# A change to a kernel

A Trainium2 kernel in raw Bass. Each change is traced through the code before it is run; then its result is given, and at the end why.

## The inputs

The reference program's inputs, by name, type and shape:

~~~text
x: float32 [2, 64, 1024]
ctx_4096: float32 [2, 1024, 1024]
L0_xattn_x1_scale: float32 [1]
L0_xattn_x1_zp: float32 [1]
L0_xattn_x2_scale: float32 [1]
L0_xattn_x2_zp: float32 [1]
L0_attn_in_proj_w: float32 [18560, 1024]
L0_attn_conv_w: float32 [10240, 1, 4]
L0_attn_conv_b: float32 [10240]
L0_attn_dt_bias: float32 [128]
L0_attn_A_log: float32 [128]
L0_attn_D: float32 [128]
L0_attn_norm_w: float32 [8192]
L0_attn_out_proj_w: float32 [1024, 8192]
L0_ffn_base_W: float32 [1024, 1024]
L0_ffn_router_W: float32 [8, 1024]
L0_ffn_lora_A: float32 [8, 1024, 16]
L0_ffn_lora_B: float32 [8, 16, 1024]
L1_xattn_W_lin1: float32 [128, 512]
L1_xattn_b_lin1: float32 [128]
L1_xattn_W_lin2: float32 [128, 512]
L1_xattn_b_lin2: float32 [128]
L1_xattn_W_conv1: float32 [64, 128]
L1_xattn_W_conv2: float32 [128, 128]
L1_xattn_W_conv3: float32 [64, 256]
L1_attn_weight: float32 [1024, 1024]
L1_attn_mask: int32 [1024, 1024]
L1_ffn_w12: float32 [2048, 1024]
L1_ffn_b12: float32 [2048]
L1_ffn_w3: float32 [1024, 1024]
L1_ffn_b3: float32 [1024]
~~~

## The kernel

This version passes the check below. Parts that the changes do not touch are left out, as marked.

~~~python
from contextlib import ExitStack
import concourse.bass as bass
from concourse import mybir
F32 = mybir.dt.float32
F16 = mybir.dt.float16
BF16 = mybir.dt.bfloat16
I32 = mybir.dt.int32
ALU = mybir.AluOpType
ACT = mybir.ActivationFunctionType
AX = mybir.AxisListType.X
P = 128
B, L, D = 2, 64, 1024
T = B * L
KC = D // P
HALF = 512
EPS = 1e-5
ROUND = 12582912.0
QMID = 128.0
QMAX = 255.0
NH, HD, NG, NS, CK = 128, 64, 8, 128, 4
DIN = NH * HD
GH = NH // NG
GB = DIN // NG // P
NBLK = DIN // P
NE, RANK = 8, 16
ER = NE * RANK
N = 1024
C = 64
NM = 4
WIN = 10
NHEAD = 4
CH = C // NHEAD
NT = N // P
BITS = 10
def fcopy(ap, dims, offset=0):
    return bass.AP(tensor=ap.tensor, offset=ap.offset + offset, ap=[list(ap.ap[0])] + [list(d) for d in dims])
class Kit:
    def __init__(self, nc, ctx):
        self.nc, self.ctx = nc, ctx
    def sb(self, name, shape, dt, ctx=None):
        return (ctx or self.ctx).enter_context(self.nc.sbuf_tensor(name, shape, dt))
    def sem(self, name):
        return self.ctx.enter_context(self.nc.semaphore(name))
class Norm:
    def __init__(self, k, nth):
        self.stat, self.std, self.turned, self.copied = k.norm_stat, k.norm_std, k.norm_turned, k.norm_copied
        self.stats = lambda count: 5 * nth + count
        self.stds = nth + 1
        self.turns = lambda count: 2 * nth - 2 + count
        self.copies = 2 * nth
def norm_vector(nc, v, k, n):
    for i in range(2):
        nc.vector.bn_stats(k.bn[:, i, :], k.x[:, i * HALF:(i + 1) * HALF]).then_inc(n.stat, 1)
    v.wait_ge(n.stat, n.stats(2))
    nc.vector.bn_aggr(k.mv[:, :], k.bn[:, :, :]).then_inc(n.stat, 1)
    v.wait_ge(n.std, n.stds)
    nc.vector.reciprocal(k.rstd[:, :], k.std[:, :]).then_inc(n.stat, 1)
    v.wait_ge(n.stat, n.stats(4))
    nc.vector.tensor_scalar(k.h[:, :], k.x[:, :], k.mv[:, 0:1], k.rstd[:, 0:1], ALU.subtract, ALU.mult).then_inc(n.stat, 1)
def norm_scalar(nc, act, k, n):
    act.wait_ge(n.stat, n.stats(3))
    nc.scalar.activation(k.std[:, :], k.mv[:, 1:2], ACT.Sqrt, bias=k.eps[:, 0:1]).then_inc(n.std, 1)
def norm_tensor(nc, pe, k, n, banks=(0, 1)):
    pe.wait_ge(n.stat, n.stats(5))
    for i in range(2):
        for j in range(4):
            c = 4 * i + j
            mm = nc.tensor.transpose(k.ps[:, banks[i], j * P:(j + 1) * P], k.h[:, c * P:(c + 1) * P], k.ident[:, :])
        mm.then_inc(n.turned, 1)
def norm_copy_scalar(nc, act, k, n, banks=(0, 1)):
    act.wait_ge(n.turned, n.turns(1))
    nc.scalar.copy(k.hT[:, 0:4, :], k.ps[:, banks[0], :].rearrange("p (c t) -> p c t", t=P)).then_inc(n.copied, 1)
def norm_copy_vector(nc, v, k, n, banks=(0, 1)):
    v.wait_ge(n.turned, n.turns(2))
    nc.vector.tensor_copy(k.hT[:, 4:8, :], k.ps[:, banks[1], :].rearrange("p (c t) -> p c t", t=P)).then_inc(n.copied, 1)
def stage_quantised_product(nc, k, dr):
    CHUNKS, BUFS, KPC = 8, 4, 2
    with ExitStack() as ctx:
# ... lines 79 to 84 left out
        sc = k.sb("scales", [P, 4], F32, ctx)
# ... lines 86 to 98 left out
        s_ct = k.sem("q_coords_turned")
# ... lines 100 to 183 left out
        def _(act):
# ... lines 185 to 192 left out
            for c in range(CHUNKS):
                buf = cbuf[:, c % BUFS]
                act.wait_ge(s_ctx[c % BUFS], 16 * (c // BUFS + 1))
                nc.scalar.activation(buf, buf, ACT.Identity, bias=sc[:, 3:4], scale=rec[:, 1:2]).then_inc(s_aff, 1)
        @block.tensor
        def _(pe):
            pe.wait_ge(s_const, 3)
            pe.wait_ge(s_co, 32)
            nc.tensor.transpose(k.ps[:, 7, 0:B * 3 * NT], crow[:, :], k.ident[0:B * 3 * NT, 0:B * 3 * NT]).then_inc(s_ct, 1)
            pe.wait_ge(s_q1, 3)
            turned = k.ps[:, 6, :].bitcast(BF16)
# ... lines 204 to 220 left out
KEY_STEPS = 10 + 7 + (BITS - 1) * (3 * 3 + 2 * 4) + 2 + 8 + 8 + 2 + 2 + 1
SHL, SAR, SHR = ALU.logical_shift_left, ALU.arith_shift_right, ALU.logical_shift_right
AND, OR, XOR = ALU.bitwise_and, ALU.bitwise_or, ALU.bitwise_xor
class SortKeys:
    def __init__(self, nc, v, k, w, s_key, s_ext, s_allmax):
        self.nc, self.v, self.k, self.w = nc, v, k, w
        self.s_key, self.s_ext, self.s_allmax = s_key, s_ext, s_allmax
        self.done = 0
        self.flat = lambda kind, i: w.q[:, kind, i].rearrange("p v b t -> p (v b t)")
        self.xyz = k.coord[:, :].rearrange("p (b c t) -> p (b c) t", b=B, c=3)
    def link(self, ins):
        self.done += 1
        ins.then_inc(self.s_key, 1)
        self.v.wait_ge(self.s_key, self.done)
    def extremes(self):
        vec, w = self.nc.vector, self.w
        vec.tensor_reduce(w.ext[:, 0:6], self.xyz, AX, ALU.max).then_inc(self.s_ext, 1)
        vec.tensor_reduce(w.ext[:, 6:12], self.xyz, AX, ALU.min, negate=True).then_inc(self.s_ext, 1)
    def quantise(self):
        vec, w, link = self.nc.vector, self.w, self.link
# ... lines 241 to 258 left out
    def transform(self, bits):
        vec, link = self.nc.vector, self.link
        X = [self.flat(1, i) for i in range(3)]
# ... lines 262 to 273 left out
    def finish(self):
        vec, w, link = self.nc.vector, self.w, self.link
        X = [self.flat(1, i) for i in range(3)]
# ... lines 277 to 279 left out
        link(vec.scalar_tensor_tensor(out=t1, in0=X[2], scalar=1, in1=X[2], op0=SHR, op1=XOR))
# ... lines 281 to 292 left out
        link(vec.scalar_tensor_tensor(out=key, in0=axis(0), scalar=2, in1=axis(2), op0=SHL, op1=OR))
        link(vec.scalar_tensor_tensor(out=key, in0=axis(1), scalar=1, in1=key, op0=SHL, op1=OR))
        top_bit = 1 << (3 * BITS - 1)
        link(vec.tensor_scalar(w.spread[:, 0:NM * B * NT], w.key[:, :], top_bit, 1, AND, SHL))
        link(vec.scalar_tensor_tensor(out=self.k.keys[:, :].bitcast(I32), in0=w.key[:, :], scalar=top_bit,
                                      in1=w.spread[:, 0:NM * B * NT], op0=XOR, op1=OR))
# ... lines 299 to 302 left out
def stage_mixer(nc, k, dr):
    TP = L + CK - 1
    NPAR = CK + 3
    G0 = 5
    with ExitStack() as ctx:
        sb = lambda name, shape, dt=F32: k.sb(name, shape, dt, ctx)
# ... lines 309 to 312 left out
        MT = sb("MT", [P, GH, T])
# ... lines 314 to 316 left out
        BT, CT = sb("BT", [P, NG, T]), sb("CT", [P, NG, T])
# ... lines 318 to 337 left out
        sem = lambda name: k.sem(f"m_{name}")
# ... lines 339 to 353 left out
        keyd = nc.dram_tensor("keys_scratch", [NM * B, N], F32).ap()
        ps = k.ps
        def chunk(j):
            return k.ring[:, 4 * j:4 * j + 4, :]
        block = ctx.enter_context(nc.Block())
        @block.sync
        def _(sp):
# ... lines 361 to 363 left out
            def load_xg(g, q, first):
                if first:
                    sp.wait_ge(s_proj, q + 2)
                else:
                    sp.wait_ge(s_proj, 4 * g + 2 + q)
                blk = g * GB + 4 * (q % 2) + (NBLK if q < 2 else 0)
                src = dr["w_in"][bass.ds(blk, 4)] if not first else dr["w_in"][blk:blk + 4]
                sp.dma_start(chunk(q), src.rearrange("j p c -> p j c")).then_inc(k.ring_in[q], 16)
            def load_out(g, h, first):
                if first:
                    if h == 0:
                        sp.wait_ge(s_proj, 1)
                else:
                    sp.wait_ge(s_out, 2 * g - 1 + h)
                blk = g * GB + 4 * h
                src = dr["w_out"][blk:blk + 4] if first else dr["w_out"][bass.ds(blk, 4)]
                sp.dma_start(chunk(4 + h), src.rearrange("j p c -> p j c")).then_inc(k.ring_in[4 + h], 16)
            for h in range(2):
                load_out(0, h, True)
# ... lines 383 to 399 left out
        def _(pe):
            norm_tensor(nc, pe, k, n)
            pe.wait_ge(n.copied, n.copies)
            def project(c, q, blocks, slot):
                bank = q % 2
                for j in range(blocks):
                    for kc in range(KC):
                        mm = nc.tensor.matmul(ps[:, bank, j * T:(j + 1) * T], k.ring[:, slot + j, kc * P:(kc + 1) * P],
                                              k.hT[:, kc, :], start=kc == 0, stop=kc == KC - 1)
                mm.then_inc(s_proj, 1)
# ... lines 410 to 419 left out
            def out_projection(g):
                if not (isinstance(g, int) and g == 0):
                    pe.wait_ge(s_xup, 2 * g)
                for h in range(2):
                    pe.wait_ge(s_yn, 2 * g + h + 1)
                    if h:
                        pe.wait_ge(s_sq, 3 * g + 3)
                        nc.tensor.matmul(ps[:, 4, 0:1], ysq[:, 0, :], ones[:, :], start=True, stop=True).then_inc(s_var, 1)
                    pe.wait_ge(k.ring_in[4 + h], 16 * (g + 2 - h))
                    for j in range(4 * h, 4 * h + 4):
# ... lines 430 to 433 left out
            def segments(g, first):
                if first:
                    pe.wait_ge(s_dtc, 2)
                else:
                    pe.wait_ge(s_xs, 2 * g)
                pe.wait_ge(s_rhs, g + 1)
                for h in range(2):
                    mm = nc.tensor.matmul(ps[:, 2 + h, :], tri_gt[:, :], seg_rhs[:, 8 * h:8 * h + 8, :], start=True, stop=True)
                mm.then_inc(s_seg, 1)
# ... lines 443 to 493 left out
            def pad(bank, half):
                for b in range(B):
                    ins = nc.scalar.copy(xpad[:, 4 * half:4 * half + 4, b, CK - 1:TP],
                                         ps[:, bank, :].rearrange("p (j t) -> p j t", t=T)[:, :, b * L:(b + 1) * L])
                ins.then_inc(s_evac, 1)
            def silu(dst, half, c):
                act.wait_ge(s_cv, 16 * c)
                nc.scalar.activation(dst, xc[:, 4 * half:4 * half + 4, :], ACT.Silu).then_inc(s_silu, 1)
# ... lines 502 to 510 left out
            def after_out(g):
                act.wait_ge(s_var, g + 1)
                nc.scalar.activation(gstd[:, :], ps[:, 4, 0:1], ACT.Sqrt, bias=k.eps[:, 0:1], scale=1.0 / (GB * P)).then_inc(s_std, 1)
            def decays(g, first):
                act.wait_ge(s_seg, g + 1)
                if not first:
                    act.wait_ge(s_M, 2 * g)
                nc.scalar.activation(decay[:, :, :].rearrange("p h l -> p (h l)"),
                                     ps[:, 2:4, :].rearrange("p a c -> p (a c)"), ACT.Exp).then_inc(s_dec, 1)
# ... lines 520 to 552 left out
        def _(v):
# ... lines 554 to 581 left out
            def convolve(half, params, c):
                for i in range(CK):
                    tap = CK - 1 - i
                    if i:
                        v.wait_ge(s_cv, 16 * c + 4 * i)
                    for j in range(4):
                        src, dst = xpad[:, 4 * half + j, :, tap:tap + L], xc[:, 4 * half + j, :].rearrange("p (b l) -> p b l", b=B)
                        if i == 0:
                            ins = vec.tensor_scalar(dst, src, params(j, tap), params(j, CK), ALU.mult, ALU.add)
                        else:
                            ins = vec.scalar_tensor_tensor(out=dst, in0=src, scalar=params(j, tap), in1=dst, op0=ALU.mult, op1=ALU.add)
                        ins.then_inc(s_cv, 1)
# ... lines 594 to 627 left out
            def after_out(g, first=False):
                v.wait_ge(s_std, g + 1)
                vec.reciprocal(grs[:, :], gstd[:, :]).then_inc(s_rs, 1)
                v.wait_ge(s_rs, g + 1)
                v.wait_ge(s_out, 2 * g + 2)
                if not (isinstance(g, int) and g == 0):
                    v.wait_ge(s_xup, 2 * g)
                for c in range(2):
                    cols = slice(c * HALF, (c + 1) * HALF)
                    vec.scalar_tensor_tensor(out=k.x[:, cols], in0=ps[:, 6 + c, :], scalar=grs[:, 0:1], in1=k.x[:, cols],
                                             op0=ALU.mult, op1=ALU.add).then_inc(s_xup, 1)
            def group(g, first):
# ... lines 640 to 656 left out
                for b in range(B):
                    tok = slice(b * L, (b + 1) * L)
                    vec.tensor_tensor(MT[tok, :, b * L:(b + 1) * L], decay[tok, :, :],
                                      fcopy(gm[tok, bass.ds(g, 1), :], [[0, GH], [1, L]]), ALU.mult).then_inc(s_M, 1)
                if first:
                    keys.transform(range(BITS - 3, BITS - 6, -1))
                for h in range(2):
                    v.wait_ge(s_xT, 2 * g + h + 1)
                    vec.tensor_tensor(xs[:, h * HALF:(h + 1) * HALF].rearrange("p (a d) -> p a d", d=HD),
                                      ps[:, 2 + h, :].rearrange("p (a d) -> p a d", d=HD),
                                      fcopy(dt_tok[:, bass.ds(g * GH + 8 * h, 8)], [[1, 8], [0, HD]]), ALU.mult).then_inc(s_xs, 1)
                if not first:
                    rank(g - 1)
# ... lines 670 to 685 left out
        def _(pool):
# ... lines 687 to 707 left out
            def scaled_steps(g, first):
                if first:
                    pool.wait_ge(s_dtc, 2)
                else:
                    pool.wait_ge(s_seg, g)
                gp.tensor_tensor(seg_rhs[:, :, :], fcopy(adt_tok[:, bass.ds(g * GH, GH)], [[1, GH], [0, L]]),
                                 fcopy(tri_le[:, :], [[0, GH], [1, L]]), ALU.mult).then_inc(s_rhs, 1)
            def load_keys(g, first):
                if not first:
                    pool.wait_ge(s_rk, 25 * g + 1)
                    pool.wait_ge(s_msum, g)
                row = keyd[bass.ds(g, 1), :]
                pool.dma_start(krow[:, :], bass.AP(tensor=row.tensor, offset=row.offset, ap=[[0, P], [1, N]])).then_inc(s_krow, 16)
                pool.dma_start(mchunk[:, :], dr["mask_t"][bass.ds(g * P, P), :]).then_inc(s_mch, 16)
# ... lines 722 to 752 left out
def stage_lora_experts(nc, k):
    SCALING = 2.0
    with ExitStack() as ctx:
        sb = lambda name, shape, dt=F32: k.sb(name, shape, dt, ctx)
        prob, nmax, esum, ersum = sb("prob", [P, NE]), sb("nmax", [P, 1]), sb("esum", [P, 1]), sb("ersum", [P, 1])
        gt, eq, before = sb("gt", [P, NE, NE]), sb("eq", [P, NE, NE]), sb("before", [P, NE, NE])
        place, wsel = sb("place", [P, NE]), sb("wsel", [P, NE])
        mid, midT = sb("mid", [P, ER]), sb("midT", [P, T])
        sem = lambda name: k.sem(f"e_{name}")
# ... lines 762 to 764 left out
        ps = k.ps
# ... lines 766 to 786 left out
        def _(act):
            norm_scalar(nc, act, k, n)
            norm_copy_scalar(nc, act, k, n)
            act.wait_ge(s_r, 1)
            nc.scalar.activation(prob[:, :], ps[:, 2, ER:ER + NE], ACT.Exp, bias=nmax[:, 0:1], accum_out=esum[:, 0:1]).then_inc(s_exp, 1)
            act.wait_ge(s_mt, 1)
            nc.scalar.copy(midT[:, :], ps[:, 5, 0:P]).then_inc(s_mc, 1)
        @block.vector
        def _(v):
# ... lines 796 to 799 left out
            def link(ins):
                done[0] += 1
                ins.then_inc(s_r, 1)
                v.wait_ge(s_r, done[0])
# ... lines 804 to 821 left out
            vec.tensor_tensor(mid[:, :].rearrange("p (e r) -> p e r", e=NE), ps[:, 2, 0:ER].rearrange("p (e r) -> p e r", e=NE),
                              fcopy(wsel[:, :], [[1, NE], [0, RANK]]), ALU.mult).then_inc(s_r, 1)
            v.wait_ge(s_out, 1)
            for c in range(2):
# ... lines 826 to 829 left out
        def _(pool):
            nc.gpsimd.memset(before[:, :, :], 1.0).then_inc(s_c, 1)
            pool.wait_ge(s_c, 1)
            nc.gpsimd.affine_select(out=before[:, :, :], in_=before[:, :, :], compare_op=ALU.is_gt, fill=0.0, base=0,
                                    pattern=[[1, NE], [-1, NE]], channel_multiplier=0).then_inc(s_c, 1)
def stage_sparse_linear_and_ffn(nc, k, dr, out):
    MB = D // P
    with ExitStack() as ctx:
        sb = lambda name, shape, dt=F32: k.sb(name, shape, dt, ctx)
# ... lines 839 to 841 left out
        sem = lambda name: k.sem(f"f_{name}")
# ... lines 843 to 846 left out
        ps = k.ps
        block = ctx.enter_context(nc.Block())
        @block.sync
        def _(sp):
            sp.dma_start(b12[:, :], dr["b12"]).then_inc(s_b, 16)
            sp.dma_start(b3[:, :], dr["L1_ffn_b3"].rearrange("(a d) -> a d", a=1)).then_inc(s_b, 16)
            for i in range(4):
                for half in range(2):
                    blk = half * MB + 2 * i
                    sp.dma_start(w12[:, blk:blk + 2, :], dr["w12"][blk:blk + 2].rearrange("j p c -> p j c")).then_inc(s_w12[i], 16)
            for c in range(2):
                sp.wait_ge(s_fin, c + 1)
                sp.dma_start(out.rearrange("b l d -> (b l) d")[:, c * HALF:(c + 1) * HALF], k.x[:, c * HALF:(c + 1) * HALF]).then_inc(s_store, 16)
            sp.wait_ge(s_store, 32)
        @block.gpsimd
        def _(pool):
            nc.gpsimd.memset(ones_row[:, :], 1.0).then_inc(s_c, 1)
# ... lines 864 to 897 left out
        def _(act):
            norm_scalar(nc, act, k, n5)
            norm_copy_scalar(nc, act, k, n5)
            norm_scalar(nc, act, k, n6)
            norm_copy_scalar(nc, act, k, n6)
            act.wait_ge(s_b, 32)
            for j in range(MB):
                act.wait_ge(s_up, 2 * j + 1)
                nc.scalar.activation(gate[:, j, :], ps[:, 2 + j % 2, 0:T], ACT.Silu, bias=b12[:, j:j + 1]).then_inc(s_gate, 1)
# ... lines 907 to 927 left out
STEP, TRIO = 24, 3
STEPS = -(-N // STEP)
LEAD = WIN // 2
ROWS = TRIO * WIN
COLS = STEP * WIN
LASTN = N - LEAD - (STEPS - 1) * STEP + LEAD
REG = LASTN - LEAD
SLOTS = 2 * B * 2
FAR = -2.0 ** 100
S_BANK = (0, 5)
PERMS = 4
class Cloud:
    def __init__(self, k, ctx):
        sb = lambda name, shape, dt=F32: k.sb(name, shape, dt, ctx)
        self.iota = sb("iota", [P, N], F16)
        self.perm = sb("perm", [P, PERMS, N], BF16)
        self.spl = sb("split", [P, 3, NT, P], BF16)
        self.f16, self.fc = sb("f16", [P, N], F16), sb("fc", [P, N])
        self.fsg = sb("sorted_rows", [P, NT, 2 * P])
        self.W = N + WIN - 1 - LEAD
        self.fsT = sb("sortedT", [P, 4, self.W])
        self.pre = sb("first_windows", [P, 4, LEAD, WIN])
        self.fTr = sb("centreT", [P, 4, N])
        self.fcl = sb("fc_last", [P, STEP])
        self.X = [sb(f"X{u}", [P, 4, STEP // TRIO * 32], F16) for u in range(2)]
        self.S = [sb(f"S{u}", [P, 2 * SLOTS, ROWS]) for u in range(2)]
        self.mx = [sb(f"mx{u}", [P, 2 * SLOTS]) for u in range(2)]
        self.den = [sb(f"den{u}", [P, 2 * SLOTS]) for u in range(2)]
        self.PP = [sb(f"PP{u}", [P, 2 * SLOTS, 32, 2], F16) for u in range(2)]
        self.PT = [sb(f"PT{u}", [P, 2 * SLOTS, 4, 32, 2], F16) for u in range(2)]
        self.PC = sb("P_turned", [P, 2 * SLOTS, 32, 2], F16)
        self.XR = [sb(f"XR{u}", [P, SLOTS, P], F16) for u in range(2)]
        self.OT = [sb(f"OT{u}", [P, 2, B, COLS]) for u in range(2)]
        self.step_sems = [k.sem(f"c_{i}") for i in ("X", "scores", "max", "shifted", "exp", "den", "P", "P_high", "P_low", "P_turned", "P_placed",
                                                    "X_turned", "X_rows", "PV", "O", "H", "reduced")]
        self.order_sems = [k.sem(f"c_{i}") for i in ("split", "f16", "weight_products", "weights_made", "centre_turned", "centre_copied", "perm",
                                                     "ordered", "rows", "sorted_turned", "sorted_copied", "windows")]
        self.rows_u, self.cols_v = sb("mask_rows", [32, P], BF16), sb("mask_cols", [32, SLOTS, ROWS], BF16)
        self.stats = sb("stats", [P, B, STEPS, 6])
        self.mvb, self.stdb, self.rsb, self.cb = sb("mvb", [P, B, 2]), sb("stdb", [P, B]), sb("rsb", [P, B]), sb("cb", [P, 1])
        self.f1, self.f2 = sb("f1", [P, N]), sb("f2", [P, B, N])
        self.lin_n, self.lin_c = sb("lin_n", [P, 2, P]), sb("lin_c", [P, NM, P])
        self.sel = sb("repeats", [P, 4, P])
        self.conv, self.blin = sb("conv_t", [P, P]), sb("b_lin", [P, 1])
        self.WN, self.WC = sb("WN", [P, 2, B, P]), sb("WC", [P, B, P])
def stage_cloud_layer(nc, k, dr, c, layer):
    O = C * layer
    nb = 1 if layer == 1 else B
    with ExitStack() as ctx:
        sem = lambda name: k.sem(f"c{layer}_{name}")
        s_w, s_c, s_sel, s_c0 = sem("weights_in"), sem("const"), sem("repeats"), sem("const0")
        s_turn, s_hT = (k.norm_turned, k.norm_copied) if layer == 1 else (sem("turned"), sem("hT"))
        s_spl, s_f16, s_wp, s_wc, s_ct, s_cc, s_perm, s_ord, s_row, s_st, s_sc, s_fs = c.order_sems
        spl0, f160, wp0, wc0, ct0, cc0, perm0, ord0, row0, st0, sc0, fs0 = ((layer - 1) * i for i in (
            5, 2, 1, 2 * B + 1, 8, 8, B * NM * NT, B * NM * NT, B * NM, 8, 8, 2 * LEAD))
        (s_X, s_S, s_max, s_sub, s_E, s_den, s_P, s_hi, s_lo, s_turned, s_PT, s_xt, s_XR, s_PV, s_O, s_H, s_red) = c.step_sems
        t0 = STEPS * (layer - 1)
        s_end, s_std = sem("end"), sem("std")
        n = Norm(k, 3) if layer == 1 else None
        turns, hT_done = (n.turns, n.copies) if n else (lambda count: count, 2)
        src = k.h if layer == 1 else c.f1
        ps = k.ps
        xt = ps[:, 2, :].bitcast(F16)
        block = ctx.enter_context(nc.Block())
        def walk(eng, body, tail):
            for it in range(4):
                body(it, it % 2)
            with eng.Fori(2, (STEPS - 1) // 2 - 1) as pair:
                for u in range(2):
                    body(pair * 2 + u, u)
            for it in range(STEPS - 3, STEPS):
                body(it, it % 2)
            tail()
        after = lambda it, lag: not isinstance(it, int) or it >= lag
        @block.sync
        def _(sp):
            sp.dma_start(c.lin_n[:, :, :], dr[f"lin_n{layer}"]).then_inc(s_w, 16)
            sp.dma_start(c.lin_c[:, :, :], dr[f"lin_c{layer}"]).then_inc(s_w, 16)
            sp.dma_start(c.conv[:, :], dr[f"conv_t{layer}"]).then_inc(s_w, 16)
            sp.dma_start(c.blin[:, :], dr[f"b_lin{layer}"]).then_inc(s_w, 16)
            if layer == 1:
                sp.dma_start(k.wt[:, :, :], dr["wt"]).then_inc(k.wt_in, 16)
                sp.dma_start(k.w3[:, :, :], dr["w3"]).then_inc(k.w3_in, 16)
        @block.tensor
        def _(pe):
# ... lines 1013 to 1016 left out
                    for j in range(4):
                        mm = nc.tensor.transpose(ps[:, i, j * P:(j + 1) * P], src[:, (4 * i + j) * P:(4 * i + j + 1) * P], k.ident[:, :])
                    mm.then_inc(s_turn, 1)
            pe.wait_ge(s_w, 64)
            for a in range(2):
                nc.tensor.matmul(ps[:, 6, a * O:(a + 1) * O], c.lin_n[:, a, :], c.conv[:, 0:O], start=True, stop=True)
            for m in range(NM):
                nc.tensor.matmul(ps[:, 6, 2 * O:3 * O], c.lin_c[:, m, :], c.conv[:, 0:O], start=m == 0, stop=m == NM - 1)
            nc.tensor.matmul(ps[:, 6, 3 * P:3 * P + 1], c.conv[:, :], c.blin[:, :], start=True, stop=True).then_inc(s_wp, 1)
            pe.wait_ge(s_hT, hT_done)
            if layer == 1:
                pe.wait_ge(s_sel, 4)
            for g in range(8):
                ab, half = g // 2, g % 2
                if g >= 2:
                    pe.wait_ge(s_cc, cc0 + g - 1)
                nc.tensor.matmul(ps[:, 4 + g % 2, :], c.sel[:, ab, :], src[:, half * HALF:(half + 1) * HALF], start=True, stop=True).then_inc(s_ct, 1)
            pe.wait_ge(s_spl, spl0 + 5)
            for b in range(B):
                for m in range(NM):
                    i = b * NM + m
                    if i >= 2:
                        pe.wait_ge(s_row, row0 + i - 1)
                    for t in range(NT):
                        pe.wait_ge(s_perm, perm0 + i * NT + t + 1)
                        for pt in range(NT):
                            for s in range(3):
                                mm = nc.tensor.matmul(ps[:, i % 2, pt * C:(pt + 1) * C], c.perm[:, t % PERMS, pt * P:(pt + 1) * P],
                                                      c.spl[:, s, t, b * C:(b + 1) * C], start=t + pt + s == 0,
                                                      stop=t == NT - 1 and pt == NT - 1 and s == 2)
                        mm.then_inc(s_ord, 1)
                pe.wait_ge(s_row, row0 + NM * (b + 1))
                for a in range(2):
                    for half in range(2):
                        g = (b * 2 + a) * 2 + half
                        if g >= 2:
                            pe.wait_ge(s_sc, sc0 + g - 1)
                        for j in range(4):
                            mm = nc.tensor.transpose(ps[:, 2 + half, j * P:(j + 1) * P], c.fsg[:, 4 * half + j, a * P:(a + 1) * P], k.ident[:, :])
                        mm.then_inc(s_st, 1)
            pe.wait_ge(s_cc, cc0 + 8)
            pe.wait_ge(s_sc, sc0 + 8)
            pe.wait_ge(s_wc, wc0 + 2 * B + 1)
            pe.wait_ge(s_f16, f160 + 2)
            def rows(it, u):
                if after(it, 1):
                    pe.wait_ge(s_XR, t0 + it)
                for slot in range(SLOTS):
                    ab, G = slot // 2, slot % 2
                    mm = nc.tensor.transpose(xt[:, slot * P:(slot + 1) * P], c.X[u][:, ab, G * P:(G + 1) * P], k.identh[:, :])
                mm.then_inc(s_xt, 1)
            def scores(it, u):
# ... lines 1069 to 1071 left out
                X = c.X[u]
# ... lines 1073 to 1083 left out
            def weighted_rows(it, u):
# ... lines 1085 to 1087 left out
                XR, PT = c.XR[u], c.PT[u]
# ... lines 1089 to 1115 left out
            def step(it, u):
                scores(it, u)
                if after(it, 1):
                    rows(it - 1, 1 - u)
                if after(it, 3):
                    weighted_rows(it - 3, 1 - u)
                if after(it, 4):
                    linear(it - 4, u)
            def tail():
                rows(STEPS - 1, 0)
                weighted_rows(STEPS - 3, 0)
                linear(STEPS - 4, 1)
                weighted_rows(STEPS - 2, 1)
                linear(STEPS - 3, 0)
                pe.wait_ge(s_XR, t0 + STEPS)
                weighted_rows(STEPS - 1, 0)
                linear(STEPS - 2, 1)
                linear(STEPS - 1, 0)
            walk(pe, step, tail)
        @block.scalar
        def _(act):
            sc = nc.scalar
            if layer == 1:
                norm_scalar(nc, act, k, n)
            act.wait_ge(s_turn, turns(1))
            sc.copy(k.hT[:, 0:4, :], ps[:, 0, :].rearrange("p (c t) -> p c t", t=P)).then_inc(s_hT, 1)
            act.wait_ge(s_hT, hT_done)
            sc.copy(c.spl[:, 0], k.hT[:, :, :]).then_inc(s_spl, 1)
            act.wait_ge(s_spl, spl0 + 2)
            rest = c.fsg[:, :, 0:P]
            sc.copy(c.spl[:, 1], rest).then_inc(s_spl, 1)
            act.wait_ge(s_spl, spl0 + 4)
            sc.copy(c.spl[:, 2], rest).then_inc(s_spl, 1)
            for g in range(8):
                act.wait_ge(s_ct, ct0 + g + 1)
                sc.copy(c.fTr[:, g // 2, g % 2 * HALF:(g % 2 + 1) * HALF], ps[:, 4 + g % 2, :]).then_inc(s_cc, 1)
            act.wait_ge(s_spl, spl0 + 5)
            for b in range(B):
                for m in range(NM):
                    i = b * NM + m
                    act.wait_ge(s_ord, ord0 + NT * (i + 1))
                    if b and m == 0:
                        act.wait_ge(s_st, st0 + 4)
                    sc.copy(fcopy(c.fsg[:, :, m * CH:], [[2 * P, NT], [C, NHEAD], [1, CH]]),
                            ps[:, i % 2, :].rearrange("p (t h c) -> p t h c", t=NT, h=NHEAD)).then_inc(s_row, 1)
                for a in range(2):
                    for half in range(2):
                        g = (b * 2 + a) * 2 + half
                        act.wait_ge(s_st, st0 + g + 1)
                        sc.copy(c.fsT[:, a * B + b, half * HALF:(half + 1) * HALF], ps[:, 2 + half, :]).then_inc(s_sc, 1)
            def unload(it, u):
                act.wait_ge(s_PV, t0 + it + 1)
                if after(it, 2):
                    act.wait_ge(s_H, t0 + it - 1)
                sc.copy(c.OT[u][:, :, :, :].rearrange("p a b n -> p a (b n)"), ps[:, 3:5, 0:2 * COLS]).then_inc(s_O, 1)
            def place(it, u):
                act.wait_ge(s_turned, t0 + it + 1)
                for q in (2, 3):
                    quad = slice(32 * q, 32 * q + 32)
                    ins = sc.copy(c.PT[u][quad, :, q, 0:ROWS, :], c.PC[quad, :, 0:ROWS, :])
                ins.then_inc(s_PT, 1)
            def copy_rows(it, u):
                act.wait_ge(s_xt, t0 + it + 1)
                sc.copy(c.XR[u][:, :, :].rearrange("p s d -> p (s d)"), xt).then_inc(s_XR, 1)
            def step(it, u):
                act.wait_ge(s_sub, t0 + it + 1)
                S = c.S[u][:, :, :].rearrange("p s i -> p (s i)")
                sc.activation(S, S, ACT.Exp, scale=float((NM * CH) ** -0.5)).then_inc(s_E, 1)
                if after(it, 3):
                    unload(it - 3, 1 - u)
# ... lines 1186 to 1188 left out
                if after(it, 2):
                    act.wait_ge(s_turned, t0 + it - 1)
                sc.copy(c.PP[u][:, :, 0:ROWS, 0], c.S[u][:, :, :]).then_inc(s_hi, 1)
                if after(it, 1):
                    place(it - 1, 1 - u)
            def tail():
                unload(STEPS - 3, 0)
                copy_rows(STEPS - 1, 0)
                place(STEPS - 1, 0)
                unload(STEPS - 2, 1)
                unload(STEPS - 1, 0)
            walk(act, step, tail)
            for b in range(nb):
                act.wait_ge(s_end, nb)
                sc.activation(c.stdb[:, b:b + 1], c.mvb[:, b, 1:2], ACT.Sqrt, bias=k.eps[:, 0:1]).then_inc(s_std, 1)
        @block.vector
        def _(v):
            vec = nc.vector
            if layer == 1:
                norm_vector(nc, v, k, n)
            v.wait_ge(s_turn, turns(2))
            vec.tensor_copy(k.hT[:, 4:8, :], ps[:, 1, :].rearrange("p (c t) -> p c t", t=P)).then_inc(s_hT, 1)
            v.wait_ge(s_hT, hT_done)
            rest = c.fsg[:, :, 0:P]
            v.wait_ge(s_spl, spl0 + 1)
            vec.tensor_tensor(rest, k.hT[:, :, :], c.spl[:, 0], ALU.subtract).then_inc(s_spl, 1)
            v.wait_ge(s_spl, spl0 + 3)
            vec.tensor_tensor(rest, rest, c.spl[:, 1], ALU.subtract).then_inc(s_spl, 1)
            v.wait_ge(s_c, 1)
            v.wait_ge(s_wp, wp0 + 1)
            for b in range(B):
                at = b * C if layer == 1 else 0
                vec.tensor_copy(c.WN[:, :, b, at:at + O], ps[:, 6, 0:2 * O].rearrange("p (a o) -> p a o", a=2)).then_inc(s_wc, 1)
            for b in range(B):
                rows = slice(b * C, (b + 1) * C)
                dst = c.WC[rows, 0, b * C:(b + 1) * C] if layer == 1 else c.WC[rows, b, :]
                vec.tensor_copy(dst, ps[rows, 6, 2 * O:3 * O]).then_inc(s_wc, 1)
            vec.tensor_copy(c.cb[:, :], ps[:, 6, 3 * P:3 * P + 1]).then_inc(s_wc, 1)
            v.wait_ge(s_c, 2)
            for b in range(B):
                for m in range(NM):
                    i = b * NM + m
                    for t in range(NT):
                        if i * NT + t >= PERMS:
                            v.wait_ge(s_ord, ord0 + i * NT + t + 1 - PERMS)
                        at = (m * B + b) * NT + t
                        vec.tensor_scalar(c.perm[:, t % PERMS, :], c.iota[:, :], k.rank[:, at:at + 1], None, ALU.is_equal).then_inc(s_perm, 1)
            v.wait_ge(s_sc, sc0 + 8)
            row = c.W
            ends = lambda at, dims: fcopy(c.fsT[:, 0, at:], [[row, 4]] + dims)
            vec.tensor_copy(c.fsT[:, :, N:row], ends(N - 1, [[0, row - N]])).then_inc(s_fs, 1)
            for i in range(LEAD):
                vec.tensor_copy(c.pre[:, :, i, 0:i + LEAD + 1], c.fsT[:, :, 0:i + LEAD + 1]).then_inc(s_fs, 1)
                if i < LEAD - 1:
                    vec.tensor_copy(c.pre[:, :, i, i + LEAD + 1:WIN], ends(i + LEAD, [[0, WIN - i - LEAD - 1]])).then_inc(s_fs, 1)
            v.wait_ge(s_c, 5)
            def reduce(it):
# ... lines 1246 to 1249 left out
                for b in range(nb):
                    H = ps[:, 7, b * COLS:b * COLS + cols]
# ... lines 1252 to 1261 left out
            def step(it, u):
                S = c.S[u]
# ... lines 1264 to 1269 left out
                vec.tensor_tensor(S[:, :, :].rearrange("p (r s) i -> p r s i", r=2), scores,
                                  fcopy(c.mx[u][:, :], [[SLOTS, 2], [1, SLOTS], [0, ROWS]]), ALU.subtract).then_inc(s_sub, 1)
                if after(it, 1):
                    turn(it - 1, 1 - u)
# ... lines 1274 to 1282 left out
            def turn(it, u):
                v.wait_ge(s_lo, t0 + it + 1)
                if after(it, 2):
                    v.wait_ge(s_PV, t0 + it - 1)
                turned = c.PT[u][:, :, :, :, :].rearrange("p s q i w -> p (s q i w)").bitcast(F32).rearrange("p (s q i) -> p s q i", q=4, i=32)
                for q in (0, 1):
                    quad = slice(32 * q, 32 * q + 32)
                    vec.transpose(turned[quad, :, q, :], words(c.PP[u])[quad])
            def turn_rest(it, u):
                if after(it, 1):
                    v.wait_ge(s_PT, t0 + it)
                vec.transpose(words(c.PC)[C:P], words(c.PP[u])[C:P]).then_inc(s_turned, 1)
            def tail():
                turn(STEPS - 1, 0)
                turn_rest(STEPS - 1, 0)
                for it in range(STEPS - 4, STEPS):
                    reduce(it)
            walk(v, step, tail)
            v.wait_ge(s_red, t0 + STEPS)
            for b in range(nb):
                vec.bn_aggr(c.mvb[:, b, :], c.stats[:, b, :, :].rearrange("p s w -> p (s w)")).then_inc(s_end, 1)
            done = nb
            def link(ins):
                nonlocal done
                done += 1
                ins.then_inc(s_end, 1)
                v.wait_ge(s_end, done)
# ... lines 1310 to 1318 left out
        def _(pool):
# ... lines 1320 to 1322 left out
            if layer == 1:
                gp.iota(c.iota[:, :], [[1, N]], base=0, channel_multiplier=0, allow_small_or_imprecise_dtypes=True).then_inc(s_c, 1)
                for a in range(2):
                    for b in range(B):
                        at = b * C + a * 2 * CH
                        gp.tensor_copy(c.sel[:, a * B + b, :].rearrange("p (r m c) -> p r m c", r=2, m=NM),
                                       fcopy(k.ident[:, at:], [[CH, 2], [0, NM], [1, CH]])).then_inc(s_sel, 1)
                for u in range(2):
                    gp.memset(c.X[u][:, :, :], 0.0).then_inc(s_c0, 1)
# ... lines 1332 to 1348 left out
                gp.memset(c.fcl[:, :], 0.0).then_inc(s_c, 1)
                pool.wait_ge(n.stat, n.stats(5))
            else:
                gp.memset(c.fcl[:, :], 0.0).then_inc(s_c, 1)
                gp.memset(c.X[0][:, :, :], 0.0).then_inc(s_c, 1)
            pool.wait_ge(s_c, 3)
            gp.tensor_copy(c.f16[:, :], src[:, :]).then_inc(s_f16, 1)
            pool.wait_ge(s_f16, f160 + 1)
            gp.tensor_copy(c.fc[:, :], c.f16[:, :]).then_inc(s_f16, 1)
            pool.wait_ge(s_f16, f160 + 2)
            gp.tensor_copy(c.fcl[:, 0:REG], c.fc[:, N - REG:N]).then_inc(s_c, 1)
            gp.tensor_copy(c.fcl[:, REG:LASTN], c.fc[:, 0:LEAD]).then_inc(s_c, 1)
            if layer == 2:
                pool.wait_ge(s_c, 5)
            pool.wait_ge(s_cc, cc0 + 8)
            pool.wait_ge(s_fs, fs0 + 2 * LEAD)
            def differences(it, u):
                if after(it, 2):
# ... lines 1367 to 1382 left out
            def step(it, u):
                S = c.S[u][:, :, :]
                over = lambda x: fcopy(x[:, :], [[1, 2 * SLOTS], [0, ROWS]])
                if not (isinstance(it, int) and it == STEPS - 1):
                    differences(it + 1, 1 - u)
                pool.wait_ge(s_den, 2 * t0 + it * 2 + 2)
                gp.tensor_tensor(S, S, over(c.den[u]), ALU.mult).then_inc(s_P, 1)
                pool.wait_ge(s_hi, t0 + it + 1)
                gp.tensor_tensor(c.PP[u][:, :, 0:ROWS, 1], S, c.PP[u][:, :, 0:ROWS, 0], ALU.subtract).then_inc(s_lo, 1)
            differences(0, 0)
            walk(pool, step, lambda: None)
def stage_cloud_output(nc, k, dr, c):
    with ExitStack() as ctx:
        sb = lambda name, shape, dt=F32: k.sb(name, shape, dt, ctx)
        res = c.fc
        conv_d, blocks, conv_2 = c.sel[:, 0:2, :], c.sel[:, 2, :], c.sel[:, 3, 0:C]
        flag = c.fsg[:, 0, 0:KC * 32]
        stats, mv, std, rs = sb("o_stats", [P, 2, 6]), sb("o_mv", [P, 2]), sb("o_std", [P, 1]), sb("o_rs", [P, 1])
        sem = lambda name: k.sem(f"o_{name}")
        s_c, s_z, s_w, s_h, s_st, s_std, s_x = (sem(i) for i in ("const", "zero", "weights_in", "h", "stat", "std", "x"))
        s_sum, s_flag, s_wt = sem("block_sums"), sem("flags"), sem("masked")
        ps = k.ps
        block = ctx.enter_context(nc.Block())
        @block.sync
        def _(sp):
            sp.dma_start(conv_2, dr["conv3_last"]).then_inc(s_w, 16)
            sp.wait_ge(s_z, 1)
            for b in range(B):
                rows = slice(b * C, (b + 1) * C)
                sp.dma_start(conv_d[rows, :, rows], dr["conv3_diag"]).then_inc(s_w, 16)
        @block.gpsimd
        def _(pool):
            gp = nc.gpsimd
            gp.memset(conv_d, 0.0).then_inc(s_z, 1)
            gp.memset(blocks, 0.0).then_inc(s_z, 1)
            pool.wait_ge(s_z, 2)
            for q in range(4):
                gp.memset(blocks[32 * q:32 * q + 32, 32 * q:32 * q + 32], 1.0).then_inc(s_c, 1)
            pool.wait_ge(k.wt_in, 16)
            pool.wait_ge(s_flag, 1)
            pool.wait_ge(s_c, 4)
            w = k.wt[:, :, :].rearrange("p k (n j) -> p (k n) j", j=32)
            gp.tensor_tensor(w, w, fcopy(flag, [[1, KC * 32], [0, 32]]), ALU.mult).then_inc(s_wt, 1)
            pool.wait_ge(s_wt, 1)
        @block.tensor
        def _(pe):
            pe.wait_ge(s_c, 4)
            nc.tensor.matmul(ps[:, 2, 0:KC * 32], blocks, k.msum[:, :], start=True, stop=True).then_inc(s_sum, 1)
            pe.wait_ge(s_w, 16 * (1 + B))
            for half in range(2):
                cols = slice(half * HALF, (half + 1) * HALF)
                nc.tensor.matmul(ps[:, half, :], conv_d[:, 0, :], k.h[:, cols], start=True, stop=False)
                nc.tensor.matmul(ps[:, half, :], conv_d[:, 1, :], c.f1[:, cols], start=False, stop=False)
                for b in range(B):
                    mm = nc.tensor.matmul(ps[b * C:(b + 1) * C, half, :], conv_2, c.f2[:, b, cols], start=False, stop=True)
                mm.then_inc(s_h, 1)
        @block.scalar
        def _(act):
            act.wait_ge(s_st, 3)
            nc.scalar.activation(std[:, :], mv[:, 1:2], ACT.Sqrt, bias=k.eps[:, 0:1]).then_inc(s_std, 1)
        @block.vector
        def _(v):
# ... lines 1445 to 1447 left out
            for half in range(2):
                v.wait_ge(s_h, half + 1)
                vec.bn_stats(stats[:, half, :], ps[:, half, :]).then_inc(s_st, 1)
            v.wait_ge(s_st, 2)
            vec.bn_aggr(mv[:, :], stats[:, :, :]).then_inc(s_st, 1)
            v.wait_ge(s_std, 1)
            vec.reciprocal(rs[:, :], std[:, :]).then_inc(s_st, 1)
            v.wait_ge(s_st, 4)
            for half in range(2):
                cols = slice(half * HALF, (half + 1) * HALF)
                vec.tensor_scalar(res[:, cols], ps[:, half, :], mv[:, 0:1], rs[:, 0:1], ALU.subtract, ALU.mult).then_inc(s_st, 1)
            v.wait_ge(s_st, 6)
            vec.scalar_tensor_tensor(out=res[:, :], in0=res[:, :], scalar=0.2, in1=res[:, :], op0=ALU.mult, op1=ALU.max).then_inc(s_st, 1)
# ... lines 1461 to 1463 left out
def stage_point_cloud(nc, k, dr):
    with ExitStack() as ctx:
        c = Cloud(k, ctx)
        stage_cloud_layer(nc, k, dr, c, 1)
        stage_cloud_layer(nc, k, dr, c, 2)
        stage_cloud_output(nc, k, dr, c)
# ... lines 1470 to 1494 left out
    for layer, perm in ((1, (2, 0, 3, 1)), (2, (1, 3, 0, 2))):
# ... lines 1496 to 1505 left out
def build(nc, dr, out, stop=99):
    with ExitStack() as ctx:
# ... lines 1508 to 1510 left out
        k.hT = k.sb("hT", [P, KC, T], F32)
# ... lines 1512 to 1524 left out
        k.norm_stat, k.norm_std, k.norm_turned, k.norm_copied = (k.sem(f"norm_{i}") for i in ("stat", "std", "turned", "copied"))
        k.moe_in = k.sem("moe_in")
        k.coord_ready = k.sem("coord_ready")
        k.ps = ctx.enter_context(nc.psum_tensor("ps", [P, 8, HALF], F32))
# ... lines 1529 to 1542 left out
def kernel(**inputs):
    import numpy as np
    import concourse.bacc as bacc
    from concourse.bass_utils import run_bass_kernel_spmd
    arrays = host_layout(inputs, np)
    nc = bacc.Bacc("TRN2", target_bir_lowering=False, num_devices=1)
    dr = {n: nc.dram_tensor(f"in_{n}", a.shape, mybir.dt.from_np(a.dtype), kind="ExternalInput").ap() for n, a in arrays.items()}
    out = nc.dram_tensor("out_0", (B, L, D), F32, kind="ExternalOutput").ap()
    build(nc, dr, out)
    result = run_bass_kernel_spmd(nc, [{f"in_{n}": a for n, a in arrays.items()}], core_ids=[0])
    return result.results[0]["out_0"]
~~~

## The check

Each version is built for the chip and then run in the instruction-level simulator with its race detector on. The run must end, and the outputs must be finite and agree with the reference within bounds. A version can fail by a data race, a semaphore race, a deadlock, NaN or inf, wrong values, a read of memory that it has not written, or a refusal by the build. The simulator fills memory that was never written with NaN and refuses most reads of bytes that still belong to an earlier tile.

## Change 1, to the kernel above

~~~diff
--- before.py
+++ after.py
@@ -936,12 +936,13 @@
 FAR = -2.0 ** 100
 S_BANK = (0, 5)
 PERMS = 4
+SCALE = 256.0
 class Cloud:
     def __init__(self, k, ctx):
         sb = lambda name, shape, dt=F32: k.sb(name, shape, dt, ctx)
         self.iota = sb("iota", [P, N], F16)
-        self.perm = sb("perm", [P, PERMS, N], BF16)
-        self.spl = sb("split", [P, 3, NT, P], BF16)
+        self.perm = sb("perm", [P, PERMS, N], F16)
+        self.spl = sb("split", [P, 2, NT, P], F16)
         self.f16, self.fc = sb("f16", [P, N], F16), sb("fc", [P, N])
         self.fsg = sb("sorted_rows", [P, NT, 2 * P])
         self.W = N + WIN - 1 - LEAD
@@ -967,7 +968,7 @@
         self.mvb, self.stdb, self.rsb, self.cb = sb("mvb", [P, B, 2]), sb("stdb", [P, B]), sb("rsb", [P, B]), sb("cb", [P, 1])
         self.f1, self.f2 = sb("f1", [P, N]), sb("f2", [P, B, N])
         self.lin_n, self.lin_c = sb("lin_n", [P, 2, P]), sb("lin_c", [P, NM, P])
-        self.sel = sb("repeats", [P, 4, P])
+        self.sel = sb("repeats", [P, 4, P], F16)
         self.conv, self.blin = sb("conv_t", [P, P]), sb("b_lin", [P, 1])
         self.WN, self.WC = sb("WN", [P, 2, B, P]), sb("WC", [P, B, P])
 def stage_cloud_layer(nc, k, dr, c, layer):
@@ -979,7 +980,7 @@
         s_turn, s_hT = (k.norm_turned, k.norm_copied) if layer == 1 else (sem("turned"), sem("hT"))
         s_spl, s_f16, s_wp, s_wc, s_ct, s_cc, s_perm, s_ord, s_row, s_st, s_sc, s_fs = c.order_sems
         spl0, f160, wp0, wc0, ct0, cc0, perm0, ord0, row0, st0, sc0, fs0 = ((layer - 1) * i for i in (
-            5, 2, 1, 2 * B + 1, 8, 8, B * NM * NT, B * NM * NT, B * NM, 8, 8, 2 * LEAD))
+            4, 2, 1, 2 * B + 1, 8, 8, B * NM * NT, B * NM * NT, B * NM, 8, 8, 2 * LEAD))
         (s_X, s_S, s_max, s_sub, s_E, s_den, s_P, s_hi, s_lo, s_turned, s_PT, s_xt, s_XR, s_PV, s_O, s_H, s_red) = c.step_sems
         t0 = STEPS * (layer - 1)
         s_end, s_std = sem("end"), sem("std")
@@ -988,6 +989,7 @@
         src = k.h if layer == 1 else c.f1
         ps = k.ps
         xt = ps[:, 2, :].bitcast(F16)
+        parts = c.fsg[:, :, :].rearrange("p t d -> p (t d)").bitcast(F16).rearrange("p (s n) -> p s n", n=N)
         block = ctx.enter_context(nc.Block())
         def walk(eng, body, tail):
             for it in range(4):
@@ -1023,15 +1025,17 @@
             for m in range(NM):
                 nc.tensor.matmul(ps[:, 6, 2 * O:3 * O], c.lin_c[:, m, :], c.conv[:, 0:O], start=m == 0, stop=m == NM - 1)
             nc.tensor.matmul(ps[:, 6, 3 * P:3 * P + 1], c.conv[:, :], c.blin[:, :], start=True, stop=True).then_inc(s_wp, 1)
-            pe.wait_ge(s_hT, hT_done)
+            pe.wait_ge(s_spl, spl0 + 2)
             if layer == 1:
                 pe.wait_ge(s_sel, 4)
             for g in range(8):
                 ab, half = g // 2, g % 2
                 if g >= 2:
                     pe.wait_ge(s_cc, cc0 + g - 1)
-                nc.tensor.matmul(ps[:, 4 + g % 2, :], c.sel[:, ab, :], src[:, half * HALF:(half + 1) * HALF], start=True, stop=True).then_inc(s_ct, 1)
-            pe.wait_ge(s_spl, spl0 + 5)
+                for s in range(2):
+                    mm = nc.tensor.matmul(ps[:, 4 + g % 2, :], c.sel[:, ab, :], parts[:, s, half * HALF:(half + 1) * HALF], start=s == 0, stop=s == 1)
+                mm.then_inc(s_ct, 1)
+            pe.wait_ge(s_spl, spl0 + 4)
             for b in range(B):
                 for m in range(NM):
                     i = b * NM + m
@@ -1040,10 +1044,10 @@
                     for t in range(NT):
                         pe.wait_ge(s_perm, perm0 + i * NT + t + 1)
                         for pt in range(NT):
-                            for s in range(3):
+                            for s in range(2):
                                 mm = nc.tensor.matmul(ps[:, i % 2, pt * C:(pt + 1) * C], c.perm[:, t % PERMS, pt * P:(pt + 1) * P],
                                                       c.spl[:, s, t, b * C:(b + 1) * C], start=t + pt + s == 0,
-                                                      stop=t == NT - 1 and pt == NT - 1 and s == 2)
+                                                      stop=t == NT - 1 and pt == NT - 1 and s == 1)
                         mm.then_inc(s_ord, 1)
                 pe.wait_ge(s_row, row0 + NM * (b + 1))
                 for a in range(2):
@@ -1137,27 +1141,24 @@
             sc = nc.scalar
             if layer == 1:
                 norm_scalar(nc, act, k, n)
+            if n:
+                act.wait_ge(n.stat, n.stats(5))
+            sc.mul(parts[:, 0, :], src[:, :], SCALE).then_inc(s_spl, 1)
             act.wait_ge(s_turn, turns(1))
             sc.copy(k.hT[:, 0:4, :], ps[:, 0, :].rearrange("p (c t) -> p c t", t=P)).then_inc(s_hT, 1)
             act.wait_ge(s_hT, hT_done)
-            sc.copy(c.spl[:, 0], k.hT[:, :, :]).then_inc(s_spl, 1)
-            act.wait_ge(s_spl, spl0 + 2)
-            rest = c.fsg[:, :, 0:P]
-            sc.copy(c.spl[:, 1], rest).then_inc(s_spl, 1)
-            act.wait_ge(s_spl, spl0 + 4)
-            sc.copy(c.spl[:, 2], rest).then_inc(s_spl, 1)
+            sc.mul(c.spl[:, 0], k.hT[:, :, :], SCALE).then_inc(s_spl, 1)
             for g in range(8):
                 act.wait_ge(s_ct, ct0 + g + 1)
-                sc.copy(c.fTr[:, g // 2, g % 2 * HALF:(g % 2 + 1) * HALF], ps[:, 4 + g % 2, :]).then_inc(s_cc, 1)
-            act.wait_ge(s_spl, spl0 + 5)
+                sc.mul(c.fTr[:, g // 2, g % 2 * HALF:(g % 2 + 1) * HALF], ps[:, 4 + g % 2, :], 1 / SCALE).then_inc(s_cc, 1)
             for b in range(B):
                 for m in range(NM):
                     i = b * NM + m
                     act.wait_ge(s_ord, ord0 + NT * (i + 1))
                     if b and m == 0:
                         act.wait_ge(s_st, st0 + 4)
-                    sc.copy(fcopy(c.fsg[:, :, m * CH:], [[2 * P, NT], [C, NHEAD], [1, CH]]),
-                            ps[:, i % 2, :].rearrange("p (t h c) -> p t h c", t=NT, h=NHEAD)).then_inc(s_row, 1)
+                    sc.mul(fcopy(c.fsg[:, :, m * CH:], [[2 * P, NT], [C, NHEAD], [1, CH]]),
+                           ps[:, i % 2, :].rearrange("p (t h c) -> p t h c", t=NT, h=NHEAD), 1 / SCALE).then_inc(s_row, 1)
                 for a in range(2):
                     for half in range(2):
                         g = (b * 2 + a) * 2 + half
@@ -1206,14 +1207,13 @@
             vec = nc.vector
             if layer == 1:
                 norm_vector(nc, v, k, n)
+            def second_part(at, whole, first, made):
+                v.wait_ge(s_spl, spl0 + made)
+                vec.scalar_tensor_tensor(out=at, in0=whole, scalar=SCALE, in1=first, op0=ALU.mult, op1=ALU.subtract).then_inc(s_spl, 1)
             v.wait_ge(s_turn, turns(2))
             vec.tensor_copy(k.hT[:, 4:8, :], ps[:, 1, :].rearrange("p (c t) -> p c t", t=P)).then_inc(s_hT, 1)
-            v.wait_ge(s_hT, hT_done)
-            rest = c.fsg[:, :, 0:P]
-            v.wait_ge(s_spl, spl0 + 1)
-            vec.tensor_tensor(rest, k.hT[:, :, :], c.spl[:, 0], ALU.subtract).then_inc(s_spl, 1)
-            v.wait_ge(s_spl, spl0 + 3)
-            vec.tensor_tensor(rest, rest, c.spl[:, 1], ALU.subtract).then_inc(s_spl, 1)
+            second_part(parts[:, 1, :], src[:, :], parts[:, 0, :], 1)
+            second_part(c.spl[:, 1], k.hT[:, :, :], c.spl[:, 0], 3)
             v.wait_ge(s_c, 1)
             v.wait_ge(s_wp, wp0 + 1)
             for b in range(B):
@@ -1395,7 +1395,8 @@
     with ExitStack() as ctx:
         sb = lambda name, shape, dt=F32: k.sb(name, shape, dt, ctx)
         res = c.fc
-        conv_d, blocks, conv_2 = c.sel[:, 0:2, :], c.sel[:, 2, :], c.sel[:, 3, 0:C]
+        free = c.perm[:, 0, :].bitcast(F32).rearrange("p (a b) -> p a b", b=P)
+        conv_d, blocks, conv_2 = free[:, 0:2, :], free[:, 2, :], free[:, 3, 0:C]
         flag = c.fsg[:, 0, 0:KC * 32]
         stats, mv, std, rs = sb("o_stats", [P, 2, 6]), sb("o_mv", [P, 2]), sb("o_std", [P, 1]), sb("o_rs", [P, 1])
         sem = lambda name: k.sem(f"o_{name}")
~~~

### Trace

1. The diff, hunk by hunk.
 - `SCALE = 256.0` is new. `c.perm` goes BF16 to F16, `c.spl` from 3 BF16 parts to 2 F16 parts, and `c.sel` from F32 to F16.
 - The `s_spl` base per layer goes from 5 to 4.
 - `parts` is a new F16 view of `c.fsg`.
 - Tensor queue: the wait before the centre products becomes `s_spl >= spl0 + 2` instead of `s_hT`. Each product is two matmuls into bank 4 or 5. The next wait becomes `spl0 + 4`, and the ordering products use two parts.
 - Scalar queue: one scaled write of `parts[:, 0, :]`, one of `c.spl[:, 0]`, and no `s_spl` wait any more. Evacuations of banks 4/5 and 0/1 scale by 1/256.
 - Vector queue: `second_part` replaces two subtractions, and its waits are `made` = 1 and 3.
 - Output stage: `conv_d`, `blocks` and `conv_2` move from `c.sel` to an F32 view of `c.perm[:, 0, :]`.

2. Sizes of the views. `c.fsg` is [P, 8, 256] F32, which is 2048 F32 or 4096 F16 per partition. `parts` is therefore [P, 4, 1024], and indices 0 and 1 take the first 4096 bytes. `c.perm[:, 0, :]` is 1024 F16 = 2048 bytes = 512 F32, which is [P, 4, 128]. `free[:, 0:2]`, `free[:, 2]` and `free[:, 3, 0:64]` all fit. Space shrinks: `spl` loses one part and `sel` halves.

3. Operand legality. The centre product has F16 `c.sel` and F16 `parts`; the ordering product has F16 `c.perm` and F16 `c.spl`. Both accumulate in the F32 tensor `k.ps`, one bank each with 512 columns. The Trainium skill's PSUM page lets ScalarE read PSUM, and `sc.mul` writes SBUF. `second_part` has two SBUF inputs starting at partition 0, so the VectorE quadrant hazard does not arise.

4. Accumulation flags. In the centre product `s = 0` has `start=True` and `s = 1` has `stop=True`, and the whole bank is covered by each. In the ordering product `start` is true only at `t + pt + s == 0`. Later column blocks find clear bits and overwrite on first touch, then add; the other 64-column blocks are disjoint. The last matmul is now `s == 1`, matching `range(2)`. This closes on the PSUM page's rule for one `first_mm` per bank.

5. Values. A normalised row of 1024 elements is bounded by about 32 in magnitude, so times 256 it stays near 8192, inside F16. The remainder is F32 `256x - part0` rounded to F16, about 22 bits in total. The evacuation multiplies by 1/256, exactly a power of two. `c.sel` and `c.perm` contain ones and zeros, exact in F16. Nothing here explains a numerical fault.

6. The `s_spl` increments, layer 1, `spl0 = 0`. They are four:
 - A1, on the scalar queue: `sc.mul(parts[:, 0, :], src[:, :], SCALE).then_inc(s_spl, 1)`.
 - V1, on the vector queue: `second_part(parts[:, 1, :], src[:, :], parts[:, 0, :], 1)`.
 - A2, on the scalar queue: `sc.mul(c.spl[:, 0], k.hT[:, :, :], SCALE).then_inc(s_spl, 1)`.
 - V2, on the vector queue: `second_part(c.spl[:, 1], k.hT[:, :, :], c.spl[:, 0], 3)`.
 The total is 4, which agrees with the new base for layer 2.

7. Which increments can give the value 1? V1 waits for `s_spl >= 1`, and V2 stands behind V1, so only the scalar queue can raise it from 0. That queue is strict FIFO, and A1 is in front of A2. The wait for 1 therefore means A1, and `parts[:, 0, :]` is made when V1 reads it. A1 itself follows `act.wait_ge(n.stat, n.stats(5))`, so `k.h` is complete.

8. Which increments can give the value 2? The candidates after A1 are V1 and A2. What holds A2? It follows `act.wait_ge(s_turn, turns(1))`, the scalar half copy, and `act.wait_ge(s_hT, hT_done)`. The last increment of `s_hT` on the vector side is the `tensor_copy` into `k.hT[:, 4:8, :]`, which the vector queue issues before V1. So A2 is released by something that precedes V1, and never by V1. The old code kept the two apart with `act.wait_ge(s_spl, spl0 + 2)`; that line is removed, and no printed scalar line replaces it. V1 in turn waits only for 1, so it does not wait for A2. A2 and V1 are concurrent.

9. Does anything depend on 2 meaning V1? The tensor queue has `pe.wait_ge(s_spl, spl0 + 2)` and then reads `parts[:, s, half * HALF:(half + 1) * HALF]` for `s = 0` and `1`. First trip, `g = 0`: `s = 1` reads `parts[:, 1, 0:512]`, which V1 writes. If A1 and A2 bring the value to 2, this read is not ordered after V1. `pe.wait_ge(s_sel, 4)` counts pool copies and says nothing of V1. The two waits for weights and transposes concern other memory. Nothing else orders the pair.

10. Layer 2, `spl0 = 4`. A1 makes 5, then A2 or V1 makes 6, and the tensor queue waits for 6. The same ambiguity stands, here without even the `s_sel` wait.

11. The wait for 3 by V2. V1 is earlier on the same queue, but could 3 be reached without V1? At most A1 and A2 come from the scalar queue, so 3 needs V1 as well, and V2 is not out yet. All three are therefore complete. `k.hT` is complete through A2's wait on `s_hT`. The wait for 4 on the tensor queue needs all four, so the ordering products are sound.

12. Reuse of `c.fsg`. The first evacuation write into it waits for `ord0 + NT * (i + 1)`. The ordering matmuls are issued after all eight centre products, and matmuls complete in program order, so the reads of `parts` are finished. V1's write and read are finished too through the wait for 4. Closed.

13. Bank reuse. Banks 0 and 1 are first rewritten after `spl0 + 4`, which follows both `hT` copies. Banks 4 and 5 are guarded by `s_cc` from `g = 2` on. The dropped `s_hT` wait protected nothing else in the centre products.

14. Output stage. The `c.perm` reads belong to the earlier block, and `conv_2`, `conv_d` and `blocks` are written before the waits `s_w >= 48` and `s_c >= 4`. Parts of that stage are left out, and no fault appears in the printed lines.

15. Weighing. The operands, sizes, values and totals close. What remains is the wait for `spl0 + 2`, which two unordered increments on different engines can satisfy. This is structural on every schedule, whichever lands first; a data race on `parts[:, 1, :]` is its consequence. The forecast is a semaphore race on `s_spl`, with an unordered read of `parts[:, 1, :]` as the alternative report.

Verdict before the run: it fails with a semaphore race (chance of passing: 4 in 100).

### Result

The version failed with a semaphore race.

~~~text
SemaphoreRace: PE (I-2303) waits for semaphore $199 c_split >= 2, which can be met by Activation (I-4566) (incremented it to 1), DVE (I-4770) (incremented it to 2) and also by Activation (I-4566) (incremented it to 1), Activation (I-4570) (incremented it to 3): on hardware the wait may pass after either.
~~~

## Trying a fix

Step 8 found it. PE I-2303 is the wait for `spl0 + 2`; Activation I-4566 is A1, DVE I-4770 V1, and Activation I-4570, which made 3, A2. The removed scalar wait set it off. A repair must order A2 after V1; restoring that wait serves both layers.

~~~diff
--- before.py
+++ after.py
@@ -1148,4 +1148,5 @@
             sc.copy(k.hT[:, 0:4, :], ps[:, 0, :].rearrange("p (c t) -> p c t", t=P)).then_inc(s_hT, 1)
             act.wait_ge(s_hT, hT_done)
+            act.wait_ge(s_spl, spl0 + 2)
             sc.mul(c.spl[:, 0], k.hT[:, :, :], SCALE).then_inc(s_spl, 1)
             for g in range(8):
~~~

The increments now form one chain: A1, V1, A2, V2, so each waited value has one meaning, in layer 2 as well. No cycle arises, since V1 needs only A1 and the vector copy in front of it needs only the transposes. Space and totals are unchanged. What remains is a fault that the race hid, in the F16 values, the reuse of `c.fsg` or the output stage's view of `c.perm`; the printed lines show none, so a pass is likely. Chance of passing: 89 in 100.

The patched version passed the check.

The pass confirms that one wait of A2 for `spl0 + 2` cures the race in both layers; the patched version was not run on a chip. No value or reuse fault showed behind it. The patch gives up the overlap of the scalar write of `c.spl[:, 0]` with the first `second_part`, and keeps the two-part F16 products. The try's words that a repair must order A2 after V1 are too strict: a separate semaphore for each of the two queues, with the waits set to match, would also give each wait one meaning.

## Why change 1 failed

The rule comes from the message: one threshold must not be reachable by different sets of increments. Where every increment adds 1, as on `s_spl`, an increment that a wait does not count must be ordered after that wait or after the increments that it counts; A2 was ordered after neither the tensor queue's wait nor V1. Before the change the two engines alternated: `act.wait_ge(s_spl, spl0 + 2)` held the next scalar write behind the vector one, and the tensor queue waited for all 5. The Trainium skill's architecture overview says that engines run in parallel and synchronise only through semaphores, so a chip could multiply an unfinished second part (not run).

The trace in hindsight. The forecast was right. Step 8 decided it, and step 9 tied it to the tensor read. Recounted, steps 6 to 11 hold for the failing version. Step 14 rested partly on left-out lines of `stage_cloud_output`, and step 5 on a row bound for layer 2's `c.f1`, whose making is partly left out. The patched version leaves the lines of steps 3 to 5 and 12 to 14 alone, so its pass settles their operand, value, bank and reuse doubts as far as the simulator's check goes. Step 10's ambiguity in layer 2 is not in the message, but it comes from the same lines, and the restored wait with `spl0` = 4 removes it too.

To carry over. When more than one engine increments a semaphore and a change removes a wait between them, or adds a wait for an intermediate count, list for each threshold waited for which sets of increments can reach it; if more than one set can, restore the order between them or give each engine its own counter.
